# Shorter tail for the last pair: final FFN output scaled and added on the Vector engine, with the last iterations reordered on ScalarE and VectorE

A Trainium2 kernel in raw Bass, reviewed for correctness before it was run.

## The reference

~~~python
import numpy as np
import jax
import jax.numpy as jnp
def _softmax(x, axis=-1):
    return jax.nn.softmax(x, axis=axis)
def _gelu(x):
    return jax.nn.gelu(x, approximate=True)
def _silu(x):
    return jax.nn.silu(x)
def _sigmoid(x):
    return jax.nn.sigmoid(x)
def _layernorm(x, axis=-1, eps=1e-05):
    m = jnp.mean(x, axis=axis, keepdims=True)
    v = jnp.var(x, axis=axis, keepdims=True)
    return (x - m) / jnp.sqrt(v + eps)
def _scatter_add(tgt, idx, src, axis=0):
    return tgt.at[idx].add(src)
def _segment_sum(src, seg, n):
    return jax.ops.segment_sum(src, seg, n)
kernel_name = 'mk_flamingo_gated_d1_seqx_r8_a9c8e6'
def setup_inputs(seed: int=0):
    np.random.seed(seed)
    _w = jnp.asarray
    def _rec_inputs():
        import jax
        import jax.numpy as jnp
        _rk = jax.random.key(seed)
        x = -0.0003929 + 0.9999 * jax.random.normal(jax.random.fold_in(_rk, 1), (16, 128, 256), jnp.float32)
        _lenS = 128 - jax.random.randint(jax.random.fold_in(_rk, 7), (16,), 0, max(1, 128 // 4) + 1, jnp.int32)
        _lenS2 = 128 - jax.random.randint(jax.random.fold_in(_rk, 8), (16,), 0, max(1, 128 // 4) + 1, jnp.int32)
        _ctx_2048P = jax.random.normal(jax.random.fold_in(_rk, 11), (16, 16, 256), jnp.float32)
        _ctx_2048c = jax.random.dirichlet(jax.random.fold_in(_rk, 511), 0.3 * jnp.ones((16,), jnp.float32), (16, 128))
        _ctx_2048t = jnp.einsum('bsk,bkd->bsd', _ctx_2048c, _ctx_2048P)
        _ctx_2048t = _ctx_2048t * jax.lax.rsqrt(jnp.mean(jnp.square(_ctx_2048t)) + 1e-12) * 0.953939
        ctx_2048 = -0.000514642 + 1.00011 * (_ctx_2048t + 0.3 * jax.random.normal(jax.random.fold_in(_rk, 611), (16, 128, 256), jnp.float32))
        _g = jax.random.normal(jax.random.fold_in(_rk, 9001), (2, 1), jnp.float32)
        _g = jnp.sign(_g) * jnp.maximum(jnp.abs(_g), 1.0) + (_g == 0) * 1.0
        g_xattn = _g[0]
        g_ffn = _g[1]
        return (x, ctx_2048, g_xattn, g_ffn)
    x, ctx_2048, g_xattn, g_ffn = _rec_inputs()
    def _L0_xattn_setup():
        import jax, jax.numpy as jnp
        import numpy as np
        DIM = 256
        NHEADS = 32
        HEAD_DIM = DIM // NHEADS
        EPS = 1e-06
        def _rmsnorm(t):
            return t * jax.lax.rsqrt(jnp.mean(t * t, axis=-1, keepdims=True) + EPS)
        key = jax.random.key(seed)
        kx, kc, kq, kk, kv = jax.random.split(key, 5)
        x = jax.random.normal(kx, (2, 512, DIM), dtype=jnp.float32)
        context = jax.random.normal(kc, (2, 64, DIM), dtype=jnp.float32)
        std = 0.02
        Wq = jax.random.normal(kq, (DIM, DIM), dtype=jnp.float32) * std
        Wk = jax.random.normal(kk, (DIM, DIM), dtype=jnp.float32) * std
        Wv = jax.random.normal(kv, (DIM, DIM), dtype=jnp.float32) * std
        return {'x': x, 'context': context, 'Wq': Wq, 'Wk': Wk, 'Wv': Wv}
    _L0_xattn_all = _L0_xattn_setup()
    _L0_xattn_in = {k: v for k, v in _L0_xattn_all.items() if k in ('Wq', 'Wk', 'Wv')}
    del _L0_xattn_all
    def _L0_ffn_setup():
        import jax, jax.numpy as jnp
        import numpy as np
        DIM = 256
        HID = 704
        ZERO_POINT = 128.0
        def _qlinear(x, wq, scale):
            W = (wq.astype(jnp.float32) - ZERO_POINT) * scale[:, None]
            return jnp.einsum('bsd,hd->bsh', x, W)
        key = jax.random.key(seed)
        ks = jax.random.split(key, 7)
        B, S = (4, 256)
        sg = jax.random.uniform(ks[1], (HID,)) * (0.02 / np.sqrt(DIM)) + 0.0001
        su = jax.random.uniform(ks[3], (HID,)) * (0.02 / np.sqrt(DIM)) + 0.0001
        sd = jax.random.uniform(ks[5], (DIM,)) * (0.02 / np.sqrt(HID)) + 0.0001
        return {'x': jax.random.normal(ks[0], (B, S, DIM), dtype=jnp.float32), 'wq_gate': jax.random.randint(ks[2], (HID, DIM), 0, 32, dtype=jnp.int32), 's_gate': sg, 'wq_up': jax.random.randint(ks[4], (HID, DIM), 0, 32, dtype=jnp.int32), 's_up': su, 'wq_down': jax.random.randint(ks[6], (DIM, HID), 0, 32, dtype=jnp.int32), 's_down': sd}
    _L0_ffn_all = _L0_ffn_setup()
    _L0_ffn_in = {k: v for k, v in _L0_ffn_all.items() if k in ('wq_gate', 's_gate', 'wq_up', 's_up', 'wq_down', 's_down')}
    del _L0_ffn_all
    return {'x': x, 'ctx_2048': ctx_2048, 'g_xattn': g_xattn, 'g_ffn': g_ffn, 'L0_xattn_Wq': _L0_xattn_in['Wq'], 'L0_xattn_Wk': _L0_xattn_in['Wk'], 'L0_xattn_Wv': _L0_xattn_in['Wv'], 'L0_ffn_wq_gate': _L0_ffn_in['wq_gate'], 'L0_ffn_s_gate': _L0_ffn_in['s_gate'], 'L0_ffn_wq_up': _L0_ffn_in['wq_up'], 'L0_ffn_s_up': _L0_ffn_in['s_up'], 'L0_ffn_wq_down': _L0_ffn_in['wq_down'], 'L0_ffn_s_down': _L0_ffn_in['s_down']}
def reference(x, ctx_2048, g_xattn, g_ffn, L0_xattn_Wq, L0_xattn_Wk, L0_xattn_Wv, L0_ffn_wq_gate, L0_ffn_s_gate, L0_ffn_wq_up, L0_ffn_s_up, L0_ffn_wq_down, L0_ffn_s_down):
    import jax
    import jax.numpy as jnp
    def _L0_xattn_ref(x, context, Wq, Wk, Wv):
        import jax, jax.numpy as jnp
        import numpy as np
        DIM = 256
        NHEADS = 32
        HEAD_DIM = DIM // NHEADS
        EPS = 1e-06
        def _rmsnorm(t):
            return t * jax.lax.rsqrt(jnp.mean(t * t, axis=-1, keepdims=True) + EPS)
        b, n, _ = x.shape
        m = context.shape[1]
        q = x @ Wq.T
        k_raw = context @ Wk.T
        v_raw = context @ Wv.T
        q = q.reshape(b, n, NHEADS, HEAD_DIM).transpose(0, 2, 1, 3)
        kv = jnp.concatenate([k_raw, v_raw], axis=-1)
        kv = kv.reshape(b, m, NHEADS, HEAD_DIM, 2)
        k = kv[..., 0].transpose(0, 2, 1, 3)
        v = kv[..., 1].transpose(0, 2, 1, 3)
        q = _rmsnorm(q)
        k = _rmsnorm(k)
        scale = HEAD_DIM ** (-0.5)
        scores = jnp.einsum('bhnd,bhmd->bhnm', q, k) * scale
        attn = jax.nn.softmax(scores, axis=-1)
        out = jnp.einsum('bhnm,bhmd->bhnd', attn, v)
        return out.transpose(0, 2, 1, 3).reshape(b, n, NHEADS * HEAD_DIM)
    def _L0_ffn_ref(x, wq_gate, s_gate, wq_up, s_up, wq_down, s_down):
        import jax, jax.numpy as jnp
        import numpy as np
        DIM = 256
        HID = 704
        ZERO_POINT = 128.0
        def _qlinear(x, wq, scale):
            W = (wq.astype(jnp.float32) - ZERO_POINT) * scale[:, None]
            return jnp.einsum('bsd,hd->bsh', x, W)
        gate = _qlinear(x, wq_gate, s_gate)
        gate = jax.nn.silu(gate)
        up = _qlinear(x, wq_up, s_up)
        return _qlinear(gate * up, wq_down, s_down)
    x = x + jnp.tanh(g_xattn[0]) * _L0_xattn_ref(_layernorm(x, axis=-1), ctx_2048, L0_xattn_Wq, L0_xattn_Wk, L0_xattn_Wv)
    x = x + jnp.tanh(g_ffn[0]) * _L0_ffn_ref(_layernorm(x, axis=-1), L0_ffn_wq_gate, L0_ffn_s_gate, L0_ffn_wq_up, L0_ffn_s_up, L0_ffn_wq_down, L0_ffn_s_down)
    return x
_drawn_inputs = setup_inputs
def setup_inputs(seed=0):
    import zlib
    import numpy as np
    out = dict(_drawn_inputs(seed))
    spreads = {}
    factors = {'L0_ffn_s_gate': 8.0, 'L0_ffn_s_up': 8.0, 'L0_ffn_s_down': 8.0}
    for name, (base, spread) in spreads.items():
        noise = np.random.default_rng([zlib.crc32(name.encode()), seed]).standard_normal(out[name].shape)
        drawn = base * np.exp(spread * noise) if base else spread * noise
        out[name] = jnp.asarray(drawn.astype(out[name].dtype))
    for name, factor in factors.items():
        out[name] = (out[name] * factor).astype(out[name].dtype)
    return out
~~~

## The kernel before

This version passed the check below.

Parts that the change does not touch are left out, as marked.

~~~python
from contextlib import ExitStack
import concourse.bass as bass
from concourse import mybir
ALU = mybir.AluOpType
ACT = mybir.ActivationFunctionType
AX = mybir.AxisListType
F32 = mybir.dt.float32
F32R = mybir.dt.float32r
F16 = mybir.dt.float16
I32 = mybir.dt.int32
P = 128
HD = 8
LN_EPS = 1e-5
RMS_EPS = 1e-6
ZERO_POINT = 128.0
MID_SCALE = 0.375 ** 0.2
NEWTON_EXCESS = 0.001
START_SCALE = (0.5 * MID_SCALE / (1 - NEWTON_EXCESS)) ** (1 / 3)
START_BITS = 1593900416.0
ROOT_STEPS = 7
UNIT = 64.0
F32R_INTEGERS = 4096.0
BLOCK = 32
SLOTW = HD + 1
HEADS_PER_OCTET = 8
LOOP = True
def build_program(nc, x, ctx, g_xattn, g_ffn, Wq, Wk, Wv, wq_gate, s_gate, wq_up, s_up, wq_down, s_down, out):
    B, S, D = x.shape
    HID = wq_gate.shape[0]
    H = D // HD
    KC = D // P
    NJ = -(-HID // P)
    LAST = HID - (NJ - 1) * P
    PAIRS = B // 2
    OCTETS = H // HEADS_PER_OCTET
    GROUPS = H // 4
    TOK = 2 * S
# ... lines 38 to 44 left out
    TASKS = ["turn0", "out0", "v0", "stackq0", "stackk0", "qk0", "ffn2", "ffn3", "ffn4", "ffn5", "turn1",
             "out1", "v1", "stackq1", "stackk1", "qk1", "turn2", "y0", "y1", "ffn0", "ffn1"]
    PREP = {"ffn2": 0, "ffn3": 1, "ffn4": 2, "ffn5": 3, "turn2": 4, "y0": 5, "y1": 6, "ffn0": 7, "ffn1": 8}
    NBANK = 3
# ... lines 49 to 58 left out
    FIRST, FIRST_STEADY, LAST_STEADY = -1, 2, PAIRS - 3
# ... lines 60 to 65 left out
    BATCHES = ((0, 1), (1, 4), (4, B))
    def since(v, least):
        return v >= least if isinstance(v, int) else True
    with ExitStack() as stack:
        def sb(name, shape, dt=F32):
            return stack.enter_context(nc.sbuf_tensor(name, shape, dt))
        def sem(name):
            return stack.enter_context(nc.semaphore(name))
# ... lines 74 to 133 left out
        score_ps = [stack.enter_context(nc.psum_tensor(f"score_ps{i}", [P, HEADS_PER_OCTET, P], F32)) for i in range(2)]
        pv_ps = stack.enter_context(nc.psum_tensor("pv_ps", [P, 512], F32))
        bank = [stack.enter_context(nc.psum_tensor(f"bank{i}", [P, 512], F32)) for i in range(NBANK)]
# ... lines 137 to 181 left out
        qk_hi_ready = sem("qk_hi_ready")
        qk_lo_ready = sem("qk_lo_ready")
        qk_parts_ready = sem("qk_parts_ready")
        scores_ready = sem("scores_ready")
        probs_ready = sem("probs_ready")
        pv_done = sem("pv_done")
        o_turned_ready = sem("o_turned_ready")
        inv_den_ready = sem("inv_den_ready")
        gated_inv_ready = sem("gated_inv_ready")
        x1_ready = sem("x1_ready")
        x2_hi_ready = sem("x2_hi_ready")
        x2_lo_ready = sem("x2_lo_ready")
        tanh_g_ready = sem("tanh_g_ready")
        silu2_ready = sem("silu2_ready")
        hidden_ready = sem("hidden_ready")
        h_hi_ready = sem("h_hi_ready")
        h_lo_ready = sem("h_lo_ready")
        y_scaled = sem("y_scaled")
        result_ready = sem("result_ready")
        def tile_of(b):
            if isinstance(b, int):
                return x_all[:, b, :]
            return x_all[:, bass.ds(b, 1), :].rearrange("p a d -> p (a d)")
        def dram_tile(t, b):
            if isinstance(b, int):
                return t[b]
            return t[bass.ds(b, 1)].rearrange("a s d -> (a s) d")
        def w_transposed(m):
            return score_ps[m % 2][:, 0:4, :] if m < 2 else score_ps[0][:, 4:8, :]
        def head_view(n, part):
            per, first, count = ((3, 0, 8), (2, 24, 4))[part]
            return bass.AP(v_blocks, (n * H + first) * BLOCK,
                           [[2 * H * BLOCK, P], [per * BLOCK, count], [BLOCK + SLOTW, per], [1, HD]])
        def run(eng, iteration, first=FIRST):
            for p in range(first, FIRST_STEADY):
                iteration(p)
            if LOOP:
                with eng.Fori(FIRST_STEADY, LAST_STEADY + 1) as p:
                    iteration(p)
            else:
                for p in range(FIRST_STEADY, LAST_STEADY + 1):
                    iteration(p)
            for p in range(LAST_STEADY + 1, PAIRS + 2):
                iteration(p)
        def here(p, task):
            return exists(p, task) if isinstance(p, int) else True
        def has_tile(p, b):
            return 0 <= b < B if isinstance(p, int) else True
        def has_roots(p, b):
            return -2 <= b <= B if isinstance(p, int) else True
        block = stack.enter_context(nc.Block())
        @block.sync
        def _(sp):
            sp.dma_start(x_all[:, 0, :], x[0]).then_inc(x_loaded[0], 16)
            sp.dma_start(w_raw[:, 0, :, :], Wq.rearrange("(c p) d -> p c d", p=P)).then_inc(w_loaded[0], 16)
            sp.dma_start(ctx_sb[:, 0, :], ctx[0]).then_inc(ctx_loaded[0], 16)
            for c, w in enumerate((Wk, Wv)):
                both = w.rearrange("(p two) d -> p two d", two=2)
                sp.dma_start(w_raw[:, 1:3, c, :], both).then_inc(w_loaded[1], 16)
            sp.dma_start(x_all[:, 1:4, :], x[1:4].rearrange("b p d -> p b d")).then_inc(x_loaded[1], 16)
            sp.dma_start(ctx_sb[:, 1, :], ctx[1]).then_inc(ctx_loaded[1], 16)
            sp.dma_start(gates[:, 0:1], g_xattn.rearrange("(a d) -> a d", a=1).to_broadcast([P, 1])).then_inc(small_loaded, 16)
            sp.dma_start(gates[:, 1:2], g_ffn.rearrange("(a d) -> a d", a=1).to_broadcast([P, 1])).then_inc(small_loaded, 16)
            sp.dma_start(down_scale[:], s_down.rearrange("(a d) -> a d", a=1).to_broadcast([P, D])).then_inc(small_loaded, 16)
            full = (NJ - 1) * P
            for k, s in enumerate((s_gate, s_up)):
                with nc.allow_non_contiguous_dma(reason="704 scales, one to a partition"):
# ... lines 249 to 255 left out
            def iteration(p):
                for e in range(2):
# ... lines 258 to 273 left out
                    if e == 1 and (not isinstance(p, int) or p >= 2):
                        for k in range(2):
                            done = 2 * (p - 2) + k
                            sp.wait_ge(result_ready, done + 3)
                            sp.dma_start(dram_tile(out, done), tile_of(done)).then_inc(stored, 16)
            for p in range(FIRST, FIRST_STEADY):
                iteration(p)
# ... lines 281 to 290 left out
        def _(pool):
# ... lines 292 to 308 left out
            last.then_inc(v_ready_ones, 1)
            nc.gpsimd.memset(y_sb[:, 0, :], 0.0).then_inc(result_ready, 1)
            nc.gpsimd.memset(y_sb[:, 1, :], 0.0).then_inc(result_ready, 1)
            def split_qk(p, e):
                b = 2 * p + e
                if not has_tile(p, b + 2):
                    return
                pool.wait_ge(qk_hi_ready, b + 3)
                nc.gpsimd.tensor_tensor(qk_parts[:, :, 1, :], qk_unit[:], qk_parts[:, :, 0, :],
                                        ALU.subtract).then_inc(qk_lo_ready, 1)
            def split_hidden(p, q, j):
                n = NJ * (p - q) + j
                pool.wait_ge(h_hi_ready, n + 1)
                r = rows(j)
                nc.gpsimd.tensor_tensor(h_lo[0:r, j, :], hidden[0:r, j % 3, :], h_hi[0:r, j, :].bitcast(F32),
                                        ALU.subtract).then_inc(h_lo_ready, 1)
            def add_attention(p, e):
                b = 2 * p + e - 1
                if has_tile(p, b):
                    k, n = use(p, f"out{e}")
                    pool.wait_ge(drained[k], n)
                    nc.gpsimd.tensor_tensor(tile_of(b), tile_of(b), attn[:], ALU.add).then_inc(x1_ready, 1)
            def add_y(p, e):
                done = 2 * (p - 2) + e
                k, n = use(p, f"y{e}")
                pool.wait_ge(drained[k], n)
                nc.gpsimd.tensor_tensor(y_sb[:, e, :], y_sb[:, e, :], down_scale[:], ALU.mult).then_inc(y_scaled, 1)
                pool.wait_ge(y_scaled, done + 1)
                nc.gpsimd.tensor_tensor(tile_of(done), tile_of(done), y_sb[:, e, :], ALU.add).then_inc(result_ready, 1)
            def qk_norm(p, e):
                b = 2 * p + e
                if not has_tile(p, b + 2):
                    return
                pool.wait_ge(root_steps, (ROOT_STEPS + 1) * (b + 3))
                k, m = use(p, f"qk{e}")
                pool.wait_ge(drained[k], m)
                if since(b, -1):
                    pool.wait_ge(qk_lo_ready, b + 2)
                nc.gpsimd.tensor_tensor(qk_unit[:], qk_raw[:], root_y[:, 0:2 * H].unsqueeze(2).to_broadcast([P, 2 * H, HD]),
                                        ALU.mult).then_inc(unit_ready, 1)
            def real(p, task):
                return here(p, task) and not (isinstance(p, int) and p == 0)
# ... lines 351 to 370 left out
        def _(act):
# ... lines 372 to 399 left out
            def drain_v(p, e):
# ... lines 401 to 404 left out
                k, m = use(p, f"v{e}")
                act.wait_ge(filled[k], m)
                if not since(b, 0):
                    act.wait_ge(v_ready_ones, 1)
# ... lines 409 to 412 left out
            def turn_hi(p, e):
                b = 2 * p + e
                if has_tile(p, b + 2):
                    k, m = use(p, f"turn{e}")
                    act.wait_ge(filled[k], m)
                    nc.scalar.copy(xc_hi[:, e, :, :].rearrange("p a n -> p (a n)"), bank[k][:]).then_inc(xc_hi_ready, 1)
            def stack_keys(p, e):
                b = 2 * p + e
                if has_tile(p, b + 1):
                    k, m = use(p, f"stackk{e}")
                    act.wait_ge(filled[k], m)
                    nc.scalar.copy(k_stack[:, 1 - e, :, :].rearrange("p g n -> p (g n)"),
                                   bank[k][:].bitcast(F16)).then_inc(drained[k], 1)
            def square(p, e):
                b = 2 * p + e
                if has_tile(p, b + 2):
                    k, m = use(p, f"qk{e}")
                    act.wait_ge(filled[k], m)
                    if since(b, -1):
                        act.wait_ge(sums_ready, b + 2)
                    nc.scalar.activation(squares[:], bank[k][:], ACT.Square).then_inc(squares_ready, 1)
            def copy_qk(p, e):
                b = 2 * p + e
                if has_tile(p, b + 2):
                    k, m = use(p, f"qk{e}")
                    act.wait_ge(filled[k], m)
                    if since(b, -1):
                        act.wait_ge(unit_ready, b + 2)
                    nc.scalar.copy(qk_raw[:].rearrange("p h d -> p (h d)"), bank[k][:]).then_inc(drained[k], 1)
            def normalize(p, e):
# ... lines 443 to 445 left out
                if isinstance(b, int):
                    batch = 1 + [b < last for first, last in BATCHES].index(True)
                    act.wait_ge(x_bias_ready, batch)
                    one = slice(b, b + 1)
                else:
                    one = bass.ds(b, 1)
                if since(b, 2):
                    k, m = use(p, "turn0") if e else use(p - 1, "turn1")
                    act.wait_ge(filled[k], m)
                nc.scalar.activation(xn[:, 1 - e, :], tile_of(b), ACT.Identity, bias=x_bias[:, one],
                                     scale=x_root[1][:, one]).then_inc(xn_ready, 1)
            def normalize2(p, e):
                b = 2 * p + e - 1
                if not has_tile(p, b):
                    return
                act.wait_ge(x1_bias_ready, b + 1)
                if since(b, 2):
                    k, m = use(p if e else p - 1, "turn2")
                    act.wait_ge(filled[k], m)
                nc.scalar.activation(x1n[:, 1 - e, :], tile_of(b), ACT.Identity, bias=x1_bias[:], scale=root_y[:, 2 * H:]).then_inc(x1n_ready, 1)
            def drain_y(p, e):
                task = f"y{e}"
                if not here(p, task):
                    return
                k, m = use(p, task)
                if isinstance(p, int) and p == 0:
                    prep(task, k, m)
                    return
                done = 2 * (p - 2) + e
                act.wait_ge(filled[k], m)
                act.wait_ge(result_ready, done + 1)
                nc.scalar.copy(y_sb[:, e, :], bank[k][:, 0:D]).then_inc(drained[k], 1)
            def tanh_chunk(p, q, j):
                task = f"ffn{j}"
                if not here(p, task):
                    return
                k, m = use(p, task)
                if isinstance(p, int) and p == 0:
                    prep(task, k, m)
                    return
                n = NJ * (p - q) + j
                act.wait_ge(filled[k], m)
                if isinstance(n, int) and n == 0:
                    act.wait_ge(scale_steps, 2)
                if since(n, 2):
                    act.wait_ge(silu2_ready, n - 1)
                r = rows(j)
# ... lines 493 to 502 left out
            def prep(task, k, m):
                part = PREP[task]
                act.wait_ge(filled[k], m)
                if part < NJ:
                    nc.scalar.copy(gu_hi[:, part, :, :, 0:rows(part)],
# ... lines 508 to 514 left out
            def turn2_hi(p):
# ... lines 516 to 518 left out
                if isinstance(p, int) and p == 0:
                    prep("turn2", k, m)
                    return
                act.wait_ge(filled[k], m)
                nc.scalar.copy(x2_hi[:].rearrange("p c n -> p (c n)"), bank[k][:]).then_inc(x2_hi_ready, 1)
            def begin(p):
# ... lines 525 to 532 left out
                exp_octet(p, 0, 1)
                if not first:
                    normalize(p, 0)
                drain_v(p, 0)
                upper(p - 1, 1, 0)
                upper(p - 1, 1, 1)
                stack_keys(p, 0)
            def iteration(p):
                first = isinstance(p, int) and p == FIRST
                square(p, 0)
                exp_octet(p, 0, 2)
                copy_qk(p, 0)
                if first:
                    normalize(p, 0)
                tanh_chunk(p, 2, 2)
                tanh_chunk(p, 2, 3)
                exp_octet(p, 0, 3)
                upper(p, 2, 2)
                tanh_chunk(p, 2, 4)
                upper(p, 2, 3)
                drain_pv(p, 1)
                exp_octet(p, 1, 0)
                tanh_chunk(p, 2, 5)
                turn_hi(p, 1)
                exp_octet(p, 1, 1)
                upper(p, 2, 4)
                normalize2(p, 0)
                upper(p, 2, 5)
                drain_v(p, 1)
                if first:
                    convert_weights()
                stack_keys(p, 1)
                normalize(p, 1)
                square(p, 1)
                copy_qk(p, 1)
                exp_octet(p, 1, 2)
                turn2_hi(p)
                drain_y(p, 0)
                exp_octet(p, 1, 3)
                normalize2(p, 1)
                drain_y(p, 1)
                tanh_chunk(p, 1, 0)
                tanh_chunk(p, 1, 1)
                begin(p + 1)
            upper_weight(0)
# ... lines 578 to 582 left out
        def _(dve):
# ... lines 584 to 586 left out
            def root_chain(buffers, cols, count, before, first=1, last=ROOT_STEPS):
                r_in, y, xy, v, q = (b[:, cols] for b in buffers)
                stt = nc.vector.scalar_tensor_tensor
                steps = (
                    lambda: stt(out=xy, in0=r_in, scalar=-1.0, in1=y, op0=ALU.mult, op1=ALU.mult),
                    lambda: stt(out=v, in0=xy, scalar=1.0, in1=y, op0=ALU.mult, op1=ALU.mult),
                    lambda: stt(out=y, in0=v, scalar=3 * START_SCALE ** 2, in1=y, op0=ALU.add, op1=ALU.mult),
                    lambda: stt(out=xy, in0=r_in, scalar=1.0, in1=y, op0=ALU.mult, op1=ALU.mult),
                    lambda: stt(out=v, in0=xy, scalar=1.0, in1=y, op0=ALU.mult, op1=ALU.mult),
                    lambda: stt(out=q, in0=v, scalar=-10 / 3 * MID_SCALE ** 2, in1=v, op0=ALU.add, op1=ALU.mult),
# ... lines 597 to 605 left out
            def x_deviations(i):
# ... lines 607 to 611 left out
                nc.vector.tensor_scalar(x_root[0][:, first:last], x_mean_var[:, first:last, 1], LN_EPS, None,
                                        ALU.add).then_inc(x_eps_added, 1)
                dve.wait_ge(x_eps_added, i + 1)
                nc.vector.tensor_scalar(x_root[1][:, first:last].bitcast(I32), x_root[0][:, first:last].bitcast(I32), -0.5,
                                        START_BITS, ALU.mult, ALU.add).then_inc(x_root_steps, 1)
                root_chain(x_root, slice(first, last), x_root_steps, (ROOT_STEPS + 1) * i)
                dve.wait_ge(x_root_steps, (ROOT_STEPS + 1) * (i + 1))
                nc.vector.scalar_tensor_tensor(out=x_bias[:, first:last], in0=x_mean_var[:, first:last, 0], scalar=-1.0,
                                               in1=x_root[1][:, first:last], op0=ALU.mult, op1=ALU.mult).then_inc(x_bias_ready, 1)
            def lower_weight(m):
                dve.wait_ge(w_hi_ready, m + 1)
# ... lines 623 to 635 left out
            def root_inputs(p, e):
# ... lines 637 to 641 left out
                if has_tile(p, b - 1):
                    nc.vector.bn_aggr(x1_mean_var[:], x1_stats[:]).then_inc(mean2_ready, 1)
                    dve.wait_ge(mean2_ready, b)
                    nc.vector.tensor_scalar(root_in[:, 2 * H:], x1_mean_var[:, 1:2], LN_EPS, None, ALU.add).then_inc(root_in_ready, 1)
                if has_tile(p, b + 2):
                    dve.wait_ge(sums_ready, b + 3)
                    nc.vector.tensor_scalar(root_in[:, 0:2 * H], sums[:], HD * RMS_EPS, UNIT ** -2, ALU.add, ALU.mult).then_inc(eps_added, 1)
                if has_tile(p, b - 1):
                    dve.wait_ge(root_in_ready, b)
                if has_tile(p, b + 2):
                    dve.wait_ge(eps_added, b + 3)
                nc.vector.tensor_scalar(root_y[:].bitcast(I32), root_in[:].bitcast(I32), -0.5, START_BITS, ALU.mult,
                                        ALU.add).then_inc(root_steps, 1)
            def x1_offset(p, e):
                b = 2 * p + e
                if has_tile(p, b - 1):
                    dve.wait_ge(root_steps, (ROOT_STEPS + 1) * (b + 3))
                    nc.vector.scalar_tensor_tensor(out=x1_bias[:], in0=x1_mean_var[:, 0:1], scalar=-1.0, in1=root_y[:, 2 * H:],
                                                   op0=ALU.mult, op1=ALU.mult).then_inc(x1_bias_ready, 1)
            def roots(p, e, first, last):
                b = 2 * p + e
                if has_roots(p, b):
                    root_chain(root, slice(0, 2 * H + 1), root_steps, (ROOT_STEPS + 1) * (b + 2), first, last)
            def turn_lo(p, e):
                b = 2 * p + e
                if has_tile(p, b + 2):
                    k, m = use(p, f"turn{e}")
                    dve.wait_ge(filled[k], m)
                    dve.wait_ge(xc_hi_ready, b + 3)
                    nc.vector.tensor_tensor(xc_lo[:, e, :, :].rearrange("p a n -> p (a n)"), bank[k][:],
                                            xc_hi[:, e, :, :].rearrange("p a n -> p (a n)").bitcast(F32),
                                            ALU.subtract).then_inc(drained[k], 1)
            def sum_squares(p, e):
                b = 2 * p + e
                if has_tile(p, b + 2):
                    wait_for_root_buffers(p, b)
                    dve.wait_ge(squares_ready, b + 3)
                    nc.vector.tensor_reduce(sums[:], squares[:].rearrange("p (h d) -> p h d", d=HD), AX.X,
                                            ALU.add).then_inc(sums_ready, 1)
            def qk_upper(p, e):
                b = 2 * p + e
# ... lines 683 to 685 left out
                if since(b, -1):
                    k, m = use(p, f"stackk{e}")
                    dve.wait_ge(filled[k], m)
                nc.vector.tensor_copy(qk_parts[:, :, 0, :], qk_unit[:]).then_inc(qk_hi_ready, 1)
            def qk_double(p, e):
# ... lines 691 to 695 left out
                W = HD // 2
# ... lines 697 to 699 left out
            def stack_queries(p, e):
                b = 2 * p + e
                if has_tile(p, b + 1):
                    k, m = use(p, f"stackq{e}")
                    dve.wait_ge(filled[k], m)
                    nc.vector.tensor_copy(q_stack[:, 1 - e, :, :].rearrange("p g n -> p (g n)"),
                                          bank[k][:].bitcast(F16)).then_inc(drained[k], 1)
            def out_reciprocal(p, e):
                b = 2 * p + e - 1
                if has_tile(p, b):
                    k, m = use(p, f"out{e}")
                    dve.wait_ge(filled[k], m)
                    nc.vector.reciprocal(inv_den[:], out_slots(k)[:, :, :, HD]).then_inc(inv_den_ready, 1)
            def out_slots(k):
                blocks = bank[k][:, 0:3 * P].rearrange("p (t c) -> p t c", c=BLOCK)
                return blocks[:, :, 0:3 * SLOTW].rearrange("p t (i c) -> p t i c", c=SLOTW)
            def gate_reciprocal(p, e):
                b = 2 * p + e - 1
                if has_tile(p, b):
                    dve.wait_ge(inv_den_ready, b + 1)
                    nc.vector.tensor_scalar(gated_inv[:], inv_den[:], tanh_gates[:, 0:1], None,
                                            ALU.mult).then_inc(gated_inv_ready, 1)
            def out_divide(p, e):
                b = 2 * p + e - 1
# ... lines 724 to 735 left out
            def statistics2(p, e):
                b = 2 * p + e - 1
                if has_tile(p, b):
                    dve.wait_ge(x1_ready, b + 1)
                    nc.vector.bn_stats(x1_stats[:], tile_of(b)).then_inc(stats2_ready, 1)
            def gate(p, q, j):
                task = f"ffn{j}"
                if not here(p, task):
# ... lines 744 to 753 left out
                nc.vector.scalar_tensor_tensor(out=silu2[0:r, j % 2, :], in0=tanh_g[0:r, j % 2, :], scalar=1.0,
                                               in1=bank[k][0:r, 0:TOK], op0=ALU.add, op1=ALU.mult).then_inc(silu2_ready, 1)
            def up(p, q, j):
                task = f"ffn{j}"
                if not here(p, task) or isinstance(p, int) and p == 0:
# ... lines 759 to 765 left out
                nc.vector.scalar_tensor_tensor(out=hidden[0:r, j % 3, :], in0=silu2[0:r, j % 2, :], scalar=scales[0:r, 2, j:j + 1],
                                               in1=bank[k][0:r, TOK:2 * TOK], op0=ALU.mult, op1=ALU.mult).then_inc(drained[k], 1)
            def prep(task, k, m):
                part = PREP[task]
                dve.wait_ge(filled[k], m)
                dve.wait_ge(prep_hi, part + 1)
                if part < NJ:
# ... lines 773 to 779 left out
                    last = nc.vector.tensor_tensor(dn_lo[0:rows(j), j, :], bank[k][0:rows(j), a * D:(a + 1) * D],
                                                   dn_hi[0:rows(j), j, :].bitcast(F32), ALU.subtract)
                last.then_inc(drained[k], 1)
            def turn2_lo(p):
                if not here(p, "turn2"):
                    return
                k, m = use(p, "turn2")
                if isinstance(p, int) and p == 0:
                    prep("turn2", k, m)
                    return
                dve.wait_ge(filled[k], m)
                dve.wait_ge(x2_hi_ready, p)
                nc.vector.tensor_tensor(x2_lo[:].rearrange("p c n -> p (c n)"), bank[k][:],
                                        x2_hi[:].rearrange("p c n -> p (c n)").bitcast(F32),
                                        ALU.subtract).then_inc(drained[k], 1)
            def prep_y(p, e):
                if isinstance(p, int) and p == 0:
                    prep(f"y{e}", *use(p, f"y{e}"))
            def scale_setup():
                dve.wait_ge(small_loaded, 16 * 7)
                for r, j0, j1 in ((P, 0, NJ - 1), (LAST, NJ - 1, NJ)):
                    nc.vector.tensor_scalar(half_gate[0:r, j0:j1], scales[0:r, 0, j0:j1], 0.5, None, ALU.mult).then_inc(scale_steps, 1)
                dve.wait_ge(scale_steps, 2)
                for r, j0, j1 in ((P, 0, NJ - 1), (LAST, NJ - 1, NJ)):
                    nc.vector.tensor_tensor(scales[0:r, 2, j0:j1], half_gate[0:r, j0:j1], scales[0:r, 1, j0:j1],
                                            ALU.mult).then_inc(scale_steps, 1)
                dve.wait_ge(tanh_ready, 1)
                nc.vector.tensor_scalar(down_scale[:], down_scale[:], tanh_gates[:, 1:2], None, ALU.mult).then_inc(scale_steps, 1)
            def widest_weight(part):
                dve.wait_ge(w_converted, 1)
                if part < 2:
                    nc.vector.tensor_reduce(weight_max[:, part:part + 1], gu_raw[:, part, 0:NJ - 1, :], AX.XY, ALU.max,
                                            apply_absolute_value=True).then_inc(w_max_steps, 1)
                    nc.vector.tensor_reduce(weight_max[0:LAST, 3 + part:4 + part], gu_raw[0:LAST, part, NJ - 1, :], AX.X, ALU.max,
                                            apply_absolute_value=True).then_inc(w_max_steps, 1)
                    return
                nc.vector.tensor_reduce(weight_max[:, 2:3], dn_raw[:], AX.XY, ALU.max, apply_absolute_value=True).then_inc(w_max_steps, 1)
# ... lines 817 to 821 left out
                dve.wait_ge(w_max_steps, 7)
                nc.vector.tensor_scalar(wide[:], wide_max[:], F32R_INTEGERS, None, ALU.is_gt).then_inc(w_max_steps, 1)
            def begin(p):
                first = isinstance(p, int) and p == FIRST
                second = isinstance(p, int) and p == FIRST + 1
                out_reciprocal(p, 0)
                turn_lo(p, 0)
                if first:
                    lower_weight(2)
                    x_statistics(1, 1, 4)
                    x_deviations(1)
                gate_reciprocal(p, 0)
                out_divide(p, 0)
                if second:
                    x_statistics(2, 10, B)
                stack_queries(p, 0)
                if second:
                    x_deviations(2)
                statistics2(p, 0)
            def iteration(p):
                first = isinstance(p, int) and p == FIRST
                second = isinstance(p, int) and p == FIRST + 1
                sum_squares(p, 0)
                root_inputs(p, 0)
                roots(p, 0, 1, 5)
                gate(p, 2, 2)
                roots(p, 0, 6, 6)
                up(p, 2, 2)
                roots(p, 0, 7, 7)
                gate(p, 2, 3)
                x1_offset(p, 0)
                up(p, 2, 3)
                qk_upper(p, 0)
                gate(p, 2, 4)
                up(p, 2, 4)
                if second:
                    widest_weight(1)
                gate(p, 2, 5)
                qk_double(p, 1)
                up(p, 2, 5)
                out_reciprocal(p, 1)
                turn_lo(p, 1)
                gate_reciprocal(p, 1)
                out_divide(p, 1)
                stack_queries(p, 1)
                if first:
                    scale_setup()
                    widest_weight(0)
                if second:
                    widest_weight(2)
                statistics2(p, 1)
                sum_squares(p, 1)
                root_inputs(p, 1)
                roots(p, 1, 1, 4)
                turn2_lo(p)
                prep_y(p, 0)
                if second:
                    any_wide_weight()
                roots(p, 1, 5, 7)
                x1_offset(p, 1)
                if first:
                    x_statistics(2, 4, 7)
                qk_upper(p, 1)
                if first:
                    x_statistics(2, 7, 10)
                prep_y(p, 1)
                gate(p, 1, 0)
                qk_double(p, 2)
                up(p, 1, 0)
                gate(p, 1, 1)
                up(p, 1, 1)
                begin(p + 1)
            begin(FIRST)
            run(dve, iteration)
        @block.tensor
        def _(pe):
            pe.wait_ge(ident_ready, 1)
            for m in range(3):
                pe.wait_ge(w_loaded[min(m, 1)], 16 * (1, 2, 2)[m])
                for k in range(KC):
                    for c in range(KC):
                        last = nc.tensor.transpose(w_transposed(m)[:, KC * k + c, :], w_raw[:, m, c, k * P:(k + 1) * P], ident[:])
                last.then_inc(w_turned, 1)
            def claim(p, task):
                k, m = use(p, task)
                if since(m, 2):
                    pe.wait_ge(drained[k], m - 1)
                return k
            def scores(p, e, t):
                b = 2 * p + e
                if not has_tile(p, b):
                    return
                o = OCTETS * b + t
                if t == 0:
                    k, m = use(p, "stackq0") if e else use(p - 1, "stackq1")
                    pe.wait_ge(drained[k], m)
                    pe.wait_ge(km_loaded[e], 64 * (p + 1))
# ... lines 919 to 927 left out
            def weigh(p, e, t):
                b = 2 * p + e
                o = OCTETS * b + t - 1
                e, t = (e, t - 1) if t else (1 - e, OCTETS - 1)
                b = b if t < OCTETS - 1 else b - 1
                if not has_tile(p, b):
# ... lines 934 to 953 left out
            def turn(p, e):
# ... lines 955 to 963 left out
                for c in range(KC):
                    last = nc.tensor.transpose(bank[k][:, c * P:(c + 1) * P], xn[:, e, c * P:(c + 1) * P], ident[:])
                last.then_inc(filled[k], 1)
            def project(dst, tile, source, column):
                n = 0
# ... lines 969 to 974 left out
            def queries_keys(p, e):
# ... lines 976 to 983 left out
                project(bank[k][:, 0:D], e, 0, 0)
                project(bank[k][:, D:2 * D], e, 1, 1).then_inc(filled[k], 1)
            def values(p, e):
                b = 2 * p + e
# ... lines 988 to 990 left out
                if isinstance(b, int) and b == -1:
                    pe.wait_ge(w_lo_ready, 3)
                project(bank[k][:, 0:D], 1 - e, 1, 2).then_inc(filled[k], 1)
            def stacks(p, e):
                b = 2 * p + e
# ... lines 996 to 999 left out
                for name in ("stackq", "stackk"):
# ... lines 1001 to 1004 left out
                    for g in range(GROUPS):
                        h = 4 * g + (0 if name == "stackq" else H)
                        src = qk_parts[:, h:h + 4, :, :].rearrange("p h a d -> p (h a d)")
                        last = nc.tensor.transpose(dst[:, g * P:(g + 1) * P], src, ident16[:])
                    last.then_inc(filled[k], 1)
            def out_rows(p, e):
                b = 2 * p + e
# ... lines 1012 to 1015 left out
                for r in range(3):
                    last = nc.tensor.transpose(bank[k][:, r * P:(r + 1) * P], o_turned[:, 1 - e, r * P:(r + 1) * P], ident[:])
                last.then_inc(filled[k], 1)
            def prep(task):
                part = PREP[task]
# ... lines 1021 to 1028 left out
                else:
                    for a in range(2):
                        j = 2 * (part - NJ) + a
                        for c in range(KC):
                            col = a * D + c * P
                            last = nc.tensor.transpose(bank[k][0:rows(j), col:col + P], dn_raw[:, c, j * P:j * P + rows(j)], ident[:])
                last.then_inc(filled[k], 1)
            def turn2(p):
                if not here(p, "turn2"):
# ... lines 1038 to 1042 left out
                for c in range(KC):
                    for e in range(2):
                        last = nc.tensor.transpose(bank[k][:, c * TOK + e * P:c * TOK + (e + 1) * P], x1n[:, e, c * P:(c + 1) * P], ident[:])
                last.then_inc(filled[k], 1)
            def chunk(p, j, wide_weights):
                task = f"ffn{j}"
# ... lines 1049 to 1057 left out
                for a in range(2):
                    n = 0
                    for c in range(KC):
                        for w, xx in products(wide_weights, gu_hi, gu_lo, x2_hi, x2_lo):
                            n += 1
                            last = nc.tensor.matmul(bank[k][0:r, a * TOK:(a + 1) * TOK], w[:, j, a, c, 0:r], xx[:, c, :],
                                                    start=(n == 1), stop=(n == (4 if wide_weights else 2) * KC))
                last.then_inc(filled[k], 1)
            def products(wide_weights, w_upper, w_lower, upper, lower):
                pairs = [(w_upper, upper), (w_upper, lower)]
                return pairs + [(w_lower, upper), (w_lower, lower)] if wide_weights else pairs
            def down(p, e, wide_weights):
# ... lines 1070 to 1076 left out
                for j in range(NJ):
# ... lines 1078 to 1080 left out
                    for w, hh in products(wide_weights, dn_hi, dn_lo, h_hi, h_lo):
                        n += 1
                        last = nc.tensor.matmul(bank[k][:, 0:D], hh[0:r, j, e * P:(e + 1) * P], w[0:r, j, :],
                                                start=(n == 1), stop=(n == (4 if wide_weights else 2) * NJ))
                last.then_inc(filled[k], 1)
            def iteration(p, wide_weights=False):
                weigh(p, 0, 0)
# ... lines 1088 to 1130 left out
INPUTS = ["x", "ctx_2048", "g_xattn", "g_ffn", "L0_xattn_Wq", "L0_xattn_Wk", "L0_xattn_Wv", "L0_ffn_wq_gate",
          "L0_ffn_s_gate", "L0_ffn_wq_up", "L0_ffn_s_up", "L0_ffn_wq_down", "L0_ffn_s_down"]
def kernel(**inputs):
# ... lines 1134 to 1138 left out
    for name in INPUTS:
        a = np.ascontiguousarray(inputs[name])
        arrays[f"{name}_dram"] = a
        args.append(nc.dram_tensor(f"{name}_dram", a.shape, mybir.dt.from_np(a.dtype), kind="ExternalInput").ap())
    x = arrays["x_dram"]
    args.append(nc.dram_tensor("out_dram", x.shape, mybir.dt.from_np(x.dtype), kind="ExternalOutput").ap())
# ... lines 1145 to 1148 left out
~~~

## The change

The change shortens the end of the pipeline. For the last pair, VectorE reads the down-projection straight from PSUM, scales it and adds it to the residual, replacing a ScalarE copy followed by two GpSimd operations. In the closing iterations ScalarE runs `normalize2(p, 0)` earlier, and in trip `PAIRS` VectorE moves the `ffn2` and `ffn3` work around the root chain. `result_ready` still counts to the values that the output stores wait for.

~~~diff
--- before.py
+++ after.py
@@ -196,8 +196,9 @@
         hidden_ready = sem("hidden_ready")
         h_hi_ready = sem("h_hi_ready")
         h_lo_ready = sem("h_lo_ready")
         y_scaled = sem("y_scaled")
+        last_y_scaled = sem("last_y_scaled")
         result_ready = sem("result_ready")
         def tile_of(b):
             if isinstance(b, int):
                 return x_all[:, b, :]
@@ -226,8 +227,10 @@
         def here(p, task):
             return exists(p, task) if isinstance(p, int) else True
         def has_tile(p, b):
             return 0 <= b < B if isinstance(p, int) else True
+        def ending(p):
+            return isinstance(p, int) and p >= PAIRS - 1
         def has_roots(p, b):
             return -2 <= b <= B if isinstance(p, int) else True
         block = stack.enter_context(nc.Block())
         @block.sync
@@ -328,8 +331,10 @@
                     k, n = use(p, f"out{e}")
                     pool.wait_ge(drained[k], n)
                     nc.gpsimd.tensor_tensor(tile_of(b), tile_of(b), attn[:], ALU.add).then_inc(x1_ready, 1)
             def add_y(p, e):
+                if isinstance(p, int) and p == PAIRS + 1:
+                    return
                 done = 2 * (p - 2) + e
                 k, n = use(p, f"y{e}")
                 pool.wait_ge(drained[k], n)
                 nc.gpsimd.tensor_tensor(y_sb[:, e, :], y_sb[:, e, :], down_scale[:], ALU.mult).then_inc(y_scaled, 1)
@@ -470,8 +475,10 @@
                 k, m = use(p, task)
                 if isinstance(p, int) and p == 0:
                     prep(task, k, m)
                     return
+                if isinstance(p, int) and p == PAIRS + 1:
+                    return
                 done = 2 * (p - 2) + e
                 act.wait_ge(filled[k], m)
                 act.wait_ge(result_ready, done + 1)
                 nc.scalar.copy(y_sb[:, e, :], bank[k][:, 0:D]).then_inc(drained[k], 1)
@@ -547,17 +554,20 @@
                 tanh_chunk(p, 2, 2)
                 tanh_chunk(p, 2, 3)
                 exp_octet(p, 0, 3)
                 upper(p, 2, 2)
+                if ending(p):
+                    normalize2(p, 0)
                 tanh_chunk(p, 2, 4)
                 upper(p, 2, 3)
                 drain_pv(p, 1)
                 exp_octet(p, 1, 0)
                 tanh_chunk(p, 2, 5)
                 turn_hi(p, 1)
                 exp_octet(p, 1, 1)
                 upper(p, 2, 4)
-                normalize2(p, 0)
+                if not ending(p):
+                    normalize2(p, 0)
                 upper(p, 2, 5)
                 drain_v(p, 1)
                 if first:
                     convert_weights()
@@ -794,8 +804,17 @@
                                         ALU.subtract).then_inc(drained[k], 1)
             def prep_y(p, e):
                 if isinstance(p, int) and p == 0:
                     prep(f"y{e}", *use(p, f"y{e}"))
+            def add_last_y(e):
+                done = B - 2 + e
+                k, n = use(PAIRS + 1, f"y{e}")
+                dve.wait_ge(filled[k], n)
+                nc.vector.tensor_tensor(attn[:], bank[k][:, 0:D], down_scale[:], ALU.mult).then_inc(last_y_scaled, 1)
+                dve.wait_ge(last_y_scaled, e + 1)
+                if e:
+                    dve.wait_ge(result_ready, done + 2)
+                nc.vector.tensor_tensor(tile_of(done), tile_of(done), attn[:], ALU.add).then_inc(result_ready, 1)
             def scale_setup():
                 dve.wait_ge(small_loaded, 16 * 7)
                 for r, j0, j1 in ((P, 0, NJ - 1), (LAST, NJ - 1, NJ)):
                     nc.vector.tensor_scalar(half_gate[0:r, j0:j1], scales[0:r, 0, j0:j1], 0.5, None, ALU.mult).then_inc(scale_steps, 1)
@@ -836,22 +855,33 @@
                     x_statistics(2, 10, B)
                 stack_queries(p, 0)
                 if second:
                     x_deviations(2)
+                if isinstance(p, int) and p == PAIRS:
+                    gate(p, 2, 2)
+                    up(p, 2, 2)
                 statistics2(p, 0)
             def iteration(p):
                 first = isinstance(p, int) and p == FIRST
                 second = isinstance(p, int) and p == FIRST + 1
                 sum_squares(p, 0)
                 root_inputs(p, 0)
-                roots(p, 0, 1, 5)
-                gate(p, 2, 2)
-                roots(p, 0, 6, 6)
-                up(p, 2, 2)
-                roots(p, 0, 7, 7)
-                gate(p, 2, 3)
-                x1_offset(p, 0)
-                up(p, 2, 3)
+                if isinstance(p, int) and p == PAIRS:
+                    roots(p, 0, 1, 2)
+                    gate(p, 2, 3)
+                    roots(p, 0, 3, 3)
+                    up(p, 2, 3)
+                    roots(p, 0, 4, 7)
+                    x1_offset(p, 0)
+                else:
+                    roots(p, 0, 1, 5)
+                    gate(p, 2, 2)
+                    roots(p, 0, 6, 6)
+                    up(p, 2, 2)
+                    roots(p, 0, 7, 7)
+                    gate(p, 2, 3)
+                    x1_offset(p, 0)
+                    up(p, 2, 3)
                 qk_upper(p, 0)
                 gate(p, 2, 4)
                 up(p, 2, 4)
                 if second:
@@ -892,8 +922,11 @@
                 up(p, 1, 1)
                 begin(p + 1)
             begin(FIRST)
             run(dve, iteration)
+            dve.wait_ge(result_ready, B)
+            add_last_y(0)
+            add_last_y(1)
         @block.tensor
         def _(pe):
             pe.wait_ge(ident_ready, 1)
             for m in range(3):
~~~

## The check

The check is the build for the chip, then a run in the instruction-level simulator with its race detector on. The run must end, and the outputs must be finite and agree with the reference within bounds. The ways it can end:

A. it passes
B. a data race: two accesses to the same memory (SBUF, PSUM or DRAM) that nothing orders, a PSUM bank conflict among them
C. a semaphore race: a wait that different increments can meet, or an increment or clear that is not ordered with a wait and can change what the wait sees
D. deadlock or hang: instructions wait on each other for ever, whether the build finds the cycle, the simulator stops, or the run times out
E. NaN or inf turns up in an output or on the way
F. wrong values: finite, but they differ from the reference by more than the check allows
G. a read of memory that was never written or still holds another tile's data, or an access out of bounds
H. the build refuses the kernel: no space, an operand or instruction that the hardware rules do not allow, or a check of the builder such as low-precision accumulation
I. the chip stops the program with an error

## The review, before the run

**Counts on `result_ready`.** With B = 16 and PAIRS = 8, the two memsets give 2. Pool's `add_y` now covers done = 0..13 and brings the count to 16. `dve.wait_ge(result_ready, B)` therefore follows every Pool increment, and VectorE adds 17 and 18. SP waits for `done + 3`, which is 17 for tile 14 and 18 for tile 15. The two engines' increments are ordered, and no count is missing.

**`drained` without the last two increments.** ScalarE returns early at p = 9, so y0 and y1 of that trip never raise `drained`. They are the last tasks: pair 7's `ffn2`..`ffn5` precede them, and `turn2`, `ffn0` and `ffn1` do not exist at p = 9. No visible `claim` follows. Pool's matching wait is skipped under the same condition.

**PSUM.** `dve.wait_ge(filled[k], n)` covers each read. Adjacent tasks y0 and y1 appear to take different banks (21 tasks over three banks), so PE filling y1 does not meet VectorE reading y0. ScalarE no longer touches either bank.

**Early `normalize2(p, 0)`, p = 7 and 8.** It needs `x1_offset(p, 0)`. On VectorE that follows gates 2 and 3, whose tanh chunks still precede it on ScalarE. At p = 8 VectorE also needs `up(8,2,3)`, which needs only older `hidden` slots. No cycle. Its `x1n` slot is guarded by the previous `turn2` fill.

**`gate(8,2,2)` and `up(8,2,2)` before `statistics2(8,0)`.** n = 38. The tanh wait is `silu2_ready >= 37`, met by `gate(7,1,0)`. Chunk `ffn2` at p = 8 uses pair 6's x2, so it does not need tile 15's statistics. Gates stay in ascending n. Root steps 1–2, 3 and 4–7 still cover 1 to 7 once each.

**Residual and scale.** Tiles 14 and 15 were finished by Pool before `x1_ready`, which VectorE has awaited. The normalization reads come before the y fill. `down_scale` was ordered before Pool's use, and hence before `result_ready` 16. Shapes match Pool's use of `attn[:]`, and the arithmetic is the same fp32 multiply and add.

**`attn`, the least trusted place.** Pool's last read of it, for tile 15, is closed by `statistics2(8,0)` waiting for `x1_ready` 16. Within `add_last_y` the read after write is closed by `dve.wait_ge(last_y_scaled, e + 1)`.

Reuse between the two calls is not closed. Call 0 ends with `tensor_tensor(tile_of(done), tile_of(done), attn[:], ALU.add)`, which reads `attn` and raises `result_ready` to 17. Call 1 waits only for `filled[k]` of y1, which PE raises independently of that add, and then writes `attn[:]`. The wait for 17, `if e: dve.wait_ge(result_ready, done + 2)`, stands after this write. There it adds little, since the wait for `last_y_scaled` 2 already follows the first add in queue order.

So a write after read on one engine has no semaphore between the two. In the Trainium skill, "VectorE: DVE Perf Modes" says the per-op drain is not a data-visibility fence; its measured failure there is read after write. An in-order datapath probably survives this write after read. The race detector may still report it.

The existing kernel hints that such pairs need ordering. `qk_norm` on Pool waits for Pool's own `qk_lo_ready` before overwriting `qk_unit`. `silu2` has two slots although VectorE both fills and reads it. `y_sb[:, e, :]` would have given separate buffers here. Putting the wait for 17 before the multiply would also close the pair.

If same-engine write after read is exempt, nothing else found should fail.

Chances: A 0.37, B 0.53, C 0.04, D 0.03, E 0.00, F 0.01, G 0.01, H 0.01, I 0.00.

Forecast: B

## The result

The version failed with a data race.

~~~text
RaceCondition: Single-core race (core 0)
WRITE(attn) without proper synchronization with prior op READ(attn) which is DVE instruction #607, but this WRITE is only synchronized with DVE instructions through #606.
Prior Instruction I-2183 : DVE TensorTensor wait:S[last_y_scaled]>=1 out=[dt.float32@x_all_set+3584:[[4096, 128], [1, 256]]] in=[dt.float32@x_all_set+3584:[[4096, 128], [1, 256]], dt.float32@attn_set:[[256, 128], [1, 256]]] op=AluOpType.add  update:S[result_ready]++1
Current Instruction I-2185 : DVE TensorTensor wait:S[filled0]>=59 out=[dt.float32@attn_set:[[256, 128], [1, 256]]] in=[dt.float32@bank0_set:[[512, 128], [1, 256]], dt.float32@down_scale_set:[[256, 128], [1, 256]]] op=AluOpType.mult  update:S[last_y_scaled]++1
~~~

## The repair

A later version passed the same check. Against the failing version:

~~~diff
--- before.py
+++ after.py
@@ -803,23 +803,21 @@
                                         x2_hi[:].rearrange("p c n -> p (c n)").bitcast(F32),
                                         ALU.subtract).then_inc(drained[k], 1)
             def prep_y(p, e):
                 if isinstance(p, int) and p == 0:
                     prep(f"y{e}", *use(p, f"y{e}"))
             def add_last_y(e):
                 done = B - 2 + e
                 k, n = use(PAIRS + 1, f"y{e}")
                 dve.wait_ge(filled[k], n)
-                nc.vector.tensor_tensor(attn[:], bank[k][:, 0:D], down_scale[:], ALU.mult).then_inc(last_y_scaled, 1)
+                nc.vector.tensor_tensor(y_sb[:, e, :], bank[k][:, 0:D], down_scale[:], ALU.mult).then_inc(last_y_scaled, 1)
                 dve.wait_ge(last_y_scaled, e + 1)
-                if e:
-                    dve.wait_ge(result_ready, done + 2)
-                nc.vector.tensor_tensor(tile_of(done), tile_of(done), attn[:], ALU.add).then_inc(result_ready, 1)
+                nc.vector.tensor_tensor(tile_of(done), tile_of(done), y_sb[:, e, :], ALU.add).then_inc(result_ready, 1)
             def scale_setup():
                 dve.wait_ge(small_loaded, 16 * 7)
                 for r, j0, j1 in ((P, 0, NJ - 1), (LAST, NJ - 1, NJ)):
                     nc.vector.tensor_scalar(half_gate[0:r, j0:j1], scales[0:r, 0, j0:j1], 0.5, None, ALU.mult).then_inc(scale_steps, 1)
                 dve.wait_ge(scale_steps, 2)
                 for r, j0, j1 in ((P, 0, NJ - 1), (LAST, NJ - 1, NJ)):
                     nc.vector.tensor_tensor(scales[0:r, 2, j0:j1], half_gate[0:r, j0:j1], scales[0:r, 1, j0:j1],
                                             ALU.mult).then_inc(scale_steps, 1)
                 dve.wait_ge(tanh_ready, 1)
~~~

## Why

The fault is in `add_last_y`. Both calls use the single buffer `attn`, and the second call overwrites it before anything waits for the first call's last read.

The order on VectorE after `run(dve, iteration)` and `dve.wait_ge(result_ready, B)` is as follows.

1. Call 0 has `done` = 16 - 2 + 0 = 14. It multiplies into `attn[:]` and raises `last_y_scaled` to 1.
2. It waits for `last_y_scaled` >= 1. Its add then reads `attn[:]` and raises `result_ready` from 16 to 17.
3. Call 1 has `done` = 15. It waits for `filled[k]` of y1 and writes `attn[:]` with its multiply.
4. Only after that write does it reach `if e:` and `dve.wait_ge(result_ready, done + 2)`, that is, 17.

The message matches this order. The prior instruction works on `x_all_set+3584`, and 14 × 256 = 3584, so it is the add of tile 14. It carries `wait:S[last_y_scaled]>=1`. The current instruction reads `bank0_set`, writes `attn_set` and updates `last_y_scaled`, so it is call 1's multiply. Its only printed wait is `S[filled0]>=59`.

PE raises that count without waiting for call 0's add. The last VectorE increment that VectorE itself had waited for came from call 0's multiply. By code order that multiply is #606 and the add is #607, so the write is one instruction short. The checker does not accept the order of one engine's queue as synchronization for this write after read.

The wait for 17 is the one that would have closed the pair, but it stands one instruction too late. Where it stands, it separates the two adds. Those touch different tiles, and both only read `attn`, so it orders no conflicting memory accesses there.

The repair replaces `attn[:]` with `y_sb[:, e, :]` in the multiply and in the add. Call 0 then owns slot 0 and call 1 owns slot 1, so no location is read by one call and written by the other. This removes the conflicting pair itself and does not merely hide it from the checker.

The new buffer is free when VectorE takes it. The two memsets and Pool's adds for tiles 0 to 13 bring `result_ready` to 16, and `dve.wait_ge(result_ready, B)` waits for all of them, Pool's last reads of `y_sb` included. ScalarE's copy into `y_sb` returns early at trip `PAIRS + 1`.

The repair also deletes the wait for `done + 2`. That deletion does not remove the race; it drops a wait that ordered no conflicting memory accesses, and the later version passed without it. Moving that wait ahead of the multiply while keeping `attn` should also order the pair; not run.

No repair line touches the reordered `gate`, `up`, `roots` and `normalize2` calls, and the later version passed with them.

The evidence does not settle whether the failing version would have produced correct values, since the race stopped it.

## On a chip

Harm on a chip is not shown. The skill page "VectorE: DVE Perf Modes" reports stale data for a read after write on VectorE with no semaphore between, but it gives no measurement of a write after read between two instructions. Other skill pages call VectorE's queue strict FIFO, which makes it likely that the add has read each element before the multiply overwrites it; that is an inference.

## The review in hindsight

The review forecast B and named the exact pair. The deciding step was "Call 1 waits only for `filled[k]` of y1, which PE raises independently of that add, and then writes `attn[:]`." It also saw that the wait for 17 stands after the write, and it named both remedies: separate `y_sb` slots, which the repair took, and moving the wait.

One argument left out a reason. The review said that the wait for 17 adds little because "the wait for `last_y_scaled` 2 already follows the first add in queue order". A second reason is that the two adds write different tiles and both only read `attn`.

The remaining doubt, whether a write after read on one engine is exempt, was left open at 0.53 against 0.37. One clue was in the code: `qk_norm` on Pool waits for Pool's own `qk_lo_ready` before overwriting `qk_unit`. The review cited it, though it concerns another engine.

## What to carry to other kernels

When a change has one engine fill and read a scratch buffer in repeated calls, check the second fill against the first call's last read, as well as each read against its own fill. In this run the race detector did not take VectorE's queue order as ordering a write after read; a wait that the reader's completion must precede, such as one on its increment, or an explicit drain has to stand before the write, and a wait placed after the write does not order it. Giving each call its own slot removes this pair; check also that an earlier wait covers each slot's previous readers and writers.
